# Execution order of the routed expert units rotated, with the staging rows, add-wait table and first weight offset moved to match

A Trainium2 kernel in raw Bass, reviewed for correctness before it was run.

## The reference

~~~python
import numpy as np
import jax
import jax.numpy as jnp
def _softmax(x, axis=-1):
    return jax.nn.softmax(x, axis=axis)
def _gelu(x):
    return jax.nn.gelu(x, approximate=True)
def _silu(x):
    return jax.nn.silu(x)
def _sigmoid(x):
    return jax.nn.sigmoid(x)
def _layernorm(x, axis=-1, eps=1e-05):
    m = jnp.mean(x, axis=axis, keepdims=True)
    v = jnp.var(x, axis=axis, keepdims=True)
    return (x - m) / jnp.sqrt(v + eps)
def _scatter_add(tgt, idx, src, axis=0):
    return tgt.at[idx].add(src)
def _segment_sum(src, seg, n):
    return jax.ops.segment_sum(src, seg, n)
kernel_name = 'mk_seq_preln_d1_jaxref_r4_b359d8'
def setup_inputs(seed: int=0):
    np.random.seed(seed)
    _w = jnp.asarray
    def _L0_attn_setup():
        import jax, jax.numpy as jnp
        import numpy as np
        import math
        N_HEAD = 16
        ROPE_BASE = 10000.0
        def _rope_as_in_source(x):
            B, H, T, hd = x.shape
            theta = 1.0 / ROPE_BASE ** (jnp.arange(0, hd, 2, dtype=jnp.float32) / hd)
            ang = jnp.arange(H, dtype=jnp.float32)[:, None] * theta[None, :]
            cos = jnp.cos(ang)[None, :, None, :]
            sin = jnp.sin(ang)[None, :, None, :]
            xr = x.reshape(B, H, T, hd // 2, 2)
            out = jnp.stack([xr[..., 0] * cos - xr[..., 1] * sin, xr[..., 1] * cos + xr[..., 0] * sin], axis=-1)
            return out.reshape(B, H, T, hd)
        key = jax.random.key(seed)
        ks = jax.random.split(key, 5)
        B, T, C = (2, 512, 256)
        s = 0.02
        return {'x': jax.random.normal(ks[0], (B, T, C), dtype=jnp.float32), 'W_attn': jax.random.normal(ks[1], (C, 3 * C), dtype=jnp.float32) * s, 'b_attn': jnp.zeros((3 * C,), dtype=jnp.float32), 'W_proj': jax.random.normal(ks[2], (C, C), dtype=jnp.float32) * s, 'b_proj': jnp.zeros((C,), dtype=jnp.float32)}
    _L0_attn_in = _L0_attn_setup()
    def _L0_ffn_setup():
        import jax, jax.numpy as jnp
        import numpy as np
        EPS = 1e-05
        LN_EPS = 1e-05
        NUM_EXPERTS = 8
        TOP_K = 2
        HIDDEN = 256
        INTER = 512
        def _swiglu(x, wg, wu, wd):
            return jax.nn.silu(x @ wg) * (x @ wu) @ wd
        key = jax.random.key(seed)
        ks = jax.random.split(key, 10)
        B, S, H, I, E = (8, 1024, HIDDEN, INTER, NUM_EXPERTS)
        std_h = 1.0 / np.sqrt(H)
        std_i = 1.0 / np.sqrt(I)
        return {'x': jax.random.normal(ks[0], (B, S, H), dtype=jnp.float32), 'ln_scale': jnp.ones((H,), dtype=jnp.float32), 'ln_bias': jnp.zeros((H,), dtype=jnp.float32), 'gate_w': jax.random.normal(ks[1], (E, H), dtype=jnp.float32) * 0.01, 'Wg': jax.random.normal(ks[2], (E, H, I), dtype=jnp.float32) * std_h, 'Wu': jax.random.normal(ks[3], (E, H, I), dtype=jnp.float32) * std_h, 'Wd': jax.random.normal(ks[4], (E, I, H), dtype=jnp.float32) * std_i, 'sWg': jax.random.normal(ks[5], (H, I), dtype=jnp.float32) * std_h, 'sWu': jax.random.normal(ks[6], (H, I), dtype=jnp.float32) * std_h, 'sWd': jax.random.normal(ks[7], (I, H), dtype=jnp.float32) * std_i}
    _L0_ffn_in = _L0_ffn_setup()
    _d = {'L0_attn_x': _L0_attn_in['x'], 'L0_attn_W_attn': _L0_attn_in['W_attn'], 'L0_attn_b_attn': _L0_attn_in['b_attn'], 'L0_attn_W_proj': _L0_attn_in['W_proj'], 'L0_attn_b_proj': _L0_attn_in['b_proj'], 'L0_ffn_ln_scale': _L0_ffn_in['ln_scale'], 'L0_ffn_ln_bias': _L0_ffn_in['ln_bias'], 'L0_ffn_gate_w': _L0_ffn_in['gate_w'], 'L0_ffn_Wg': _L0_ffn_in['Wg'], 'L0_ffn_Wu': _L0_ffn_in['Wu'], 'L0_ffn_Wd': _L0_ffn_in['Wd'], 'L0_ffn_sWg': _L0_ffn_in['sWg'], 'L0_ffn_sWu': _L0_ffn_in['sWu'], 'L0_ffn_sWd': _L0_ffn_in['sWd']}
    _x0 = _d['L0_attn_x']
    _d['L0_attn_x'] = jax.random.normal(jax.random.fold_in(jax.random.key(seed), 1), (16, 512, 256), dtype=_x0.dtype)
    del _x0
    return _d
def reference(L0_attn_x, L0_attn_W_attn, L0_attn_b_attn, L0_attn_W_proj, L0_attn_b_proj, L0_ffn_ln_scale, L0_ffn_ln_bias, L0_ffn_gate_w, L0_ffn_Wg, L0_ffn_Wu, L0_ffn_Wd, L0_ffn_sWg, L0_ffn_sWu, L0_ffn_sWd):
    def _L0_attn_ref(x, W_attn, b_attn, W_proj, b_proj):
        import jax, jax.numpy as jnp
        import numpy as np
        import math
        N_HEAD = 16
        ROPE_BASE = 10000.0
        def _rope_as_in_source(x):
            B, H, T, hd = x.shape
            theta = 1.0 / ROPE_BASE ** (jnp.arange(0, hd, 2, dtype=jnp.float32) / hd)
            ang = jnp.arange(H, dtype=jnp.float32)[:, None] * theta[None, :]
            cos = jnp.cos(ang)[None, :, None, :]
            sin = jnp.sin(ang)[None, :, None, :]
            xr = x.reshape(B, H, T, hd // 2, 2)
            out = jnp.stack([xr[..., 0] * cos - xr[..., 1] * sin, xr[..., 1] * cos + xr[..., 0] * sin], axis=-1)
            return out.reshape(B, H, T, hd)
        B, T, C = x.shape
        H = N_HEAD
        hd = C // H
        qkv = x @ W_attn + b_attn
        q, k, v = jnp.split(qkv, 3, axis=2)
        q = q.reshape(B, T, H, hd).transpose(0, 2, 1, 3)
        k = k.reshape(B, T, H, hd).transpose(0, 2, 1, 3)
        v = v.reshape(B, T, H, hd).transpose(0, 2, 1, 3)
        q = _rope_as_in_source(q)
        k = _rope_as_in_source(k)
        att = jnp.einsum('bhqd,bhkd->bhqk', q, k) * (1.0 / math.sqrt(hd))
        causal = jnp.tril(jnp.ones((T, T), dtype=bool))
        att = jnp.where(causal[None, None, :, :], att, -jnp.inf)
        att = jax.nn.softmax(att, axis=-1)
        y = jnp.einsum('bhqk,bhkd->bhqd', att, v)
        y = y.transpose(0, 2, 1, 3).reshape(B, T, C)
        return y @ W_proj + b_proj
    def _L0_ffn_ref(x, ln_scale, ln_bias, gate_w, Wg, Wu, Wd, sWg, sWu, sWd):
        import jax, jax.numpy as jnp
        import numpy as np
        EPS = 1e-05
        LN_EPS = 1e-05
        NUM_EXPERTS = 8
        TOP_K = 2
        HIDDEN = 256
        INTER = 512
        def _swiglu(x, wg, wu, wd):
            return jax.nn.silu(x @ wg) * (x @ wu) @ wd
        B, S, H = x.shape
        xf = x.reshape(-1, H)
        mu = jnp.mean(xf, axis=-1, keepdims=True)
        var = jnp.var(xf, axis=-1, keepdims=True)
        xn = (xf - mu) * jax.lax.rsqrt(var + LN_EPS) * ln_scale + ln_bias
        logits = xn @ gate_w.T
        probs = jax.nn.softmax(logits, axis=-1)
        tk_probs, tk_idx = jax.lax.top_k(probs, TOP_K)
        tk_probs = tk_probs / (jnp.sum(tk_probs, axis=-1, keepdims=True) + EPS)
        onehot = tk_idx[..., None] == jnp.arange(NUM_EXPERTS)[None, None, :]
        w = jnp.sum(tk_probs[..., None] * onehot.astype(tk_probs.dtype), axis=1)
        out = _swiglu(xf, sWg, sWu, sWd)
        for e in range(NUM_EXPERTS):
            out = out + w[:, e:e + 1] * _swiglu(xf, Wg[e], Wu[e], Wd[e])
        return out.reshape(B, S, H)
    x = L0_attn_x
    x = x + _L0_attn_ref(_layernorm(x, axis=-1), L0_attn_W_attn, L0_attn_b_attn, L0_attn_W_proj, L0_attn_b_proj)
    x = x + _L0_ffn_ref(_layernorm(x, axis=-1), L0_ffn_ln_scale, L0_ffn_ln_bias, L0_ffn_gate_w, L0_ffn_Wg, L0_ffn_Wu, L0_ffn_Wd, L0_ffn_sWg, L0_ffn_sWu, L0_ffn_sWd)
    return x
_drawn_inputs = setup_inputs
def setup_inputs(seed=0):
    import zlib
    import numpy as np
    out = dict(_drawn_inputs(seed))
    spreads = {'L0_attn_b_attn': (0.0, 0.1),
     'L0_attn_b_proj': (0.0, 0.1),
     'L0_ffn_ln_scale': (1.0, 0.2),
     'L0_ffn_ln_bias': (0.0, 0.1)}
    factors = {}
    for name, (base, spread) in spreads.items():
        noise = np.random.default_rng([zlib.crc32(name.encode()), seed]).standard_normal(out[name].shape)
        drawn = base * np.exp(spread * noise) if base else spread * noise
        out[name] = jnp.asarray(drawn.astype(out[name].dtype))
    for name, factor in factors.items():
        out[name] = (out[name] * factor).astype(out[name].dtype)
    return out
~~~

## The kernel before

This version passed the check below.

Parts that the change does not touch are left out, as marked.

~~~python
from contextlib import ExitStack
import numpy as np
import concourse.bass as bass
from concourse import mybir
F32 = mybir.dt.float32
F32R = mybir.dt.float32r
F16 = mybir.dt.float16
BF16 = mybir.dt.bfloat16
I32 = mybir.dt.int32
ALU = mybir.AluOpType
ACT = mybir.ActivationFunctionType
AX_X = mybir.AxisListType.X
RMAX = bass.bass_isa.ReduceOp.max
P = 128
EPS = 1e-5
X_SCALE = 2048.0
SHIFT_UNIT = 32768.0
MASKED = -1e30
ROWS_AHEAD = 4
GATHERED = 8
class Count:
    def __init__(self, sem):
        self.sem, self.base, self.n = sem, 0, 0
    def link(self, engine, instruction):
        instruction.then_inc(self.sem, 1)
        self.n += 1
        engine.wait_ge(self.sem, self.base + self.n)
def some(value):
    return not isinstance(value, int) or value > 0
def build(nc, x, w_attn, b_attn, w_proj, b_proj, ln_scale, ln_bias, gate_w, Wg, Wu, Wd, sWg, sWu, sWd, rope, out):
    NTOK, C = x.shape
    T = 512
    NB = NTOK // T
    NT = T // P
    H = 16
    HD = C // H
    GH = 4
    NG = H // GH
    UN = 5
    LOADS = 12 * 16
    MROWS = 2 * 16
    KR = 48
    E = Wg.shape[0]
    HID = Wg.shape[2]
    TILES = NTOK // P
    BLOCKS = (2 * NTOK + E * (P - 1)) // P
    DBL = NTOK // P
    SINGLE = BLOCKS - 2 * DBL
    UNITS = DBL + SINGLE
    APART = DBL // (SINGLE + 1)
    assert SINGLE == E - 1 and DBL == APART * (SINGLE + 1)
    CC, HC = C // P, HID // P
    WG, WU, WD = 0, 2 * CC * HID, 4 * CC * HID
    SLOT = 4 * CC * HID + 2 * HC * C
    def scratch(name, shape, dt):
        return nc.dram_tensor(name, shape, dt, kind="Internal").ap()
# ... lines 57 to 63 left out
    with ExitStack() as ctx:
        def sb(name, shape, dt):
            return ctx.enter_context(nc.sbuf_tensor(name, shape, dt))
        ctx_a = ctx.enter_context(ExitStack())
        def sb_a(name, shape, dt):
            return ctx_a.enter_context(nc.sbuf_tensor(name, shape, dt))
        def sem(name):
            return ctx.enter_context(nc.semaphore(name))
        pair_s = ctx.enter_context(nc.psum_tensor("pair_s", [P, 2, 512], F32))
        pair_t = ctx.enter_context(nc.psum_tensor("pair_t", [P, 2, 512], F32))
        bank = [pair_s[:, 0], pair_s[:, 1], pair_t[:, 0], pair_t[:, 1]]
        bank += [ctx.enter_context(nc.psum_tensor(f"bank{i}", [P, 512], F32)) for i in range(4, 8)]
# ... lines 76 to 143 left out
        xtl = [x_in[:, k].rearrange("p t c -> p (t c)").bitcast(F16).rearrange("p (c n) -> p c n", c=2 * CC)
               for k in range(2)]
        xtl.append(xn[:].rearrange("p t c -> p (t c)").bitcast(F16).rearrange("p (c n) -> p c n", c=2 * CC))
        xtl += [qkh, qkl, qkf[:].rearrange("p i t -> p (i t)").bitcast(F16).rearrange("p (c n) -> p c n", c=2 * CC)]
        ctx_a.close()
# ... lines 149 to 154 left out
        hth2, htl2 = (early[:, 2 * HID * k:2 * HID * (k + 1)].bitcast(F16).rearrange(
            "p (a c n) -> p a c n", a=2, c=HC) for k in (1, 2))
        ysb = sb("ysb", [P, ROWS_AHEAD + 1, C], F32)
        x1t = sb("x1t", [P, ROWS_AHEAD, C], F32)
        spare = wbuf[:, (E - 1) * SLOT:]
        xtl_end = spare[:, 0:2 * CC * 4 * P].rearrange("p (c n) -> p c n", c=2 * CC)
# ... lines 161 to 180 left out
        one_from = sb("one_from", [P, 1], F32)
        slot_f = sb("slot_f", [P, 2, TILES], F32)
        slot_i = sb("slot_i", [P, 2, TILES], I32)
        row_i = sb("row_i", [P, 3, 2, TILES], I32)
        dest_i = sb("dest_i", [P, TILES, 2], I32)
        tok_w = sb("tok_w", [P, TILES, 2, 2], I32)
        tok_rows = sb("tok_rows", [P, BLOCKS, 2], I32)
        no_tok = sb("no_tok", [P, BLOCKS, 2], I32)
        row_w = sb("row_w", [P, BLOCKS], F32)
        unit_cmp = sb("unit_cmp", [1, UNITS, E - 1], F32)
        unit_f = sb("unit_f", [1, UNITS], F32)
        unit_off = sb("unit_off", [1, UNITS], I32)
        one_cmp = sb("one_cmp", [1, SINGLE + 1, E - 1], F32)
        one_f = sb("one_f", [1, 3, SINGLE + 1], F32)
        spilt = sb("spilt", [1, 1], F32)
        dbl_new = sb("dbl_new", [1, DBL, E - 1], F32)
        dbl_first = sb("dbl_first", [1, DBL], F32)
        blk_f = sb("blk_f", [1, DBL, 2], F32)
        blk_turn = sb("blk_turn", [1, 2 * DBL], F32)
        blk_wait = sb("blk_wait", [1, 2 * DBL], I32)
        ps_x, ps_l = bank[3], bank[5]
        ps_x16 = ps_x[:].bitcast(F16)
        ps_r = bank[5]
        ps_gate, ps_up, ps_down = (bank[0], bank[2]), (bank[1], bank[7]), (bank[4], bank[6])
        names = ("k_filled const_in w_in x_in0 x_in1 res_in ops0 ops1 qks0 qks1 "
                 "pool_const attn_w qk_topped biascols scales_done "
                 "xn_done shift_done xnT_in xh_done xl_done qk_in qkf_done qkh_done qkl_done v_in v_done "
                 "s_in max_done m_in m_done mrow_in t_in exp_done sel_done pv_in o_done "
                 "ot_in y_done yT_in yT_done pr_in x1_done xb_done "
                 "var_done rstd_done varb_done rstdb_done xf_done hi_done lo_done "
                 "x1_out0 x1_out1 xhl_out0 xhl_out1 dve_link pool_link "
                 "shw_in shsplit_done misc_in bconst rowg0 rowg1 rowg2 rowg3 rowg4 rowg5 rowg6 rowg7 x1t_in0 x1t_in1 x1t_in2 x1t_in3 w_exp "
                 "g_in sg_done u_in h_done hh_done hl_done yp_in y_out "
                 "y_st0 y_st1 y_st2 y_st3 lg_in top_in topped wmax_done whi_done wlo_done gprep gsum sums_taken peak_in peak_out "
                 "stats_taken x1_taken route_var route_rstd exp_in exp_out sel_ready totals_in totals_taken ranks_in slots_done "
                 "zero_st scattered0 scattered1 scattered2 rows_in blk_done added0 added1 added2 added3 added4 spare_st "
                 "lrow_in0 lrow_in1 lrow_in2 lrow_in3 lrow_in4 lrow_in5 lrow_in6 xtr_in0 xtr_in1 xts_in0 xts_in1 xts_in2 xts_in3 row_w_done "
                 "weights_done pool_passed sp_passed dve_passed").split()
        S = {n: sem(n) for n in names}
# ... lines 220 to 224 left out
        XN_BANK, QK_BANK, V_BANK = (ps_q, ps_y), (ps_s[0], ps_s[1], ps_o, ps_q), ps_t
        LOADS_AT, FIRST_AT, SCALE_AT, SECOND_AT = 2, 8, 17, 18
        EXP_AT, TOTALS_AT, RANKS_AT, SCATTERS_AT = 4, 4, 5, 15
        LAG, MAXIMA, M_ROWS, M_SP, O_OUT = 8, 0, 1, 2, 3
        MIX = (0, 2, 2, 3)
        XN_T, XN_HIGH, XN_LOW = ((0, 1), (0, 2)), ((0, 1), (0, 2)), ((0, 1), (0, 3))
        QK, QK_ROWS = ((0, 4), (1, 4), (2, 4), (3, 1)), ((1, 0), (2, 0), (3, 0), (3, 4))
        QK_HIGH, QK_LOW = ((1, 1), (2, 1), (3, 1), (0, 0)), ((1, 2), (2, 2), (3, 3), (0, 1))
        V_PROJ, V_PROJ_B, VALUES = ((1, 2), (2, 1)), ((1, 3), (2, 1)), ((1, 3), (2, 3))
        QK_STORE, QK_LOAD = ((2, 3), (0, 2)), ((2, 3), (0, 3))
        STATS, VARIANCE, RSTD, SHIFT = ((1, 0), (1, 2)), (1, 4), (1, 4), (2, 1)
        NORMALISE = ((2, 2), (2, 3), (2, 3), (3, 3))
        O_T = ((1, 4), (2, 2), (3, 2), (0, 1))
        DIVIDE = ((2, 1), (2, 2), (3, 2), (0, 2))
        Y_T, Y_OUT = ((2, 3), (0, 3)), ((3, 1), (0, 4))
        PROJ, PROJ_B = ((3, 3), (1, 1)), ((3, 4), (1, 1))
        X_BIAS = ((1, 4), (2, 0), (2, 3), (2, 4))
        X1, X1_STATS, X1_VARIANCE = ((3, 4), (1, 1)), ((0, 0), (1, 2)), ((0, 4), (2, 4))
        RSTD_B, ROWS = ((0, 4), (3, 0)), ((1, 3), (3, 1))
        HIGH, LOW = ((1, 4), (3, 1)), ((2, 0), (3, 3))
        XRES, ROWS_OUT = (1, 2), ((2, 2), (3, 4))
        PREP_MAX, PREP_TOP, PREP_SPREAD, PREP_SCALE, PREP_SUM, PREP_TAKE = (0, 4), (1, 0), (1, 1), (1, 1), (1, 2), (1, 3)
        PREP_HIGH, PREP_LOW = ((1, 2), (1, 3), (1, 4)), ((1, 3), (1, 4), (2, 0))
        def head_lag(table, j):
            return 0 if table[j] >= O_T[0] else 1
        def half_lag(j, *tables):
            lag, before = head_lag(PROJ_B, j), PROJ_B[j]
# ... lines 252 to 254 left out
            assert lag < 2
            return lag
        STEPS = (X1, X1_STATS, X1_VARIANCE, RSTD_B, ROWS, HIGH, LOW, ROWS_OUT)
        def heads_here(at, table, b, prev, prev2):
            return [(j, b - 1 - head_lag(table, j)) for j in range(len(table))
                    if table[j] == at and (prev2 if head_lag(table, j) else prev)]
        def halves_here(at, table, b, prev, prev2):
            before = STEPS[:[table is t for t in STEPS].index(True) + 1]
            return [(j, b - 1 - half_lag(j, *before)) for j in range(2)
                    if table[j] == at and (prev2 if half_lag(j, *before) else prev)]
        def batches(engine, body):
# ... lines 266 to 278 left out
        row_gathered = [S[f"rowg{k}"] for k in range(GATHERED)]
        y_added = [S[f"added{k}"] for k in range(ROWS_AHEAD + 1)]
        y_stored = [S[f"y_st{k}"] for k in range(ROWS_AHEAD)]
        x1_loaded = [S[f"x1t_in{k}"] for k in range(ROWS_AHEAD)]
        scattered = [S[f"scattered{k}"] for k in range(3)]
        xtl_loaded = [S[f"lrow_in{k}"] for k in range(7)]
        N_SH = TILES
        SH_UNITS = TILES // 2
        DRAIN = [(NB, g, s) for g in range(NG) for s in range(UN)][9:] + [
            (NB + 1, g, s) for g in range(NG) for s in range(UN)]
        PAIRS = 2 * (NB - 1)
        assert len(DRAIN) > PAIRS
        def drain_slot(b, g, s):
            return DRAIN.index((b, g, s)) if (b, g, s) in DRAIN else PAIRS + 1
        def columns_of(q):
            return (0, 16) if q == 0 else (6, 16) if q == NB - 1 else (1 + (q - 1) % 5, 16 * ((q - 1) // 5) + 16)
        def expert_parts(n, begin, step):
            return [(m // 3, m % 3) for m in range(step * (n - begin), step * (n - begin) + step) if 0 <= m < 3 * E]
        ORDER = []
        for d in range(DBL):
            ORDER.append((d, 2 * d, 2))
            if d % APART == APART - 1 and d < DBL - 1:
                ORDER.append((DBL + d // APART, 2 * DBL + d // APART, 1))
        assert len(ORDER) == UNITS
        BLOCK_AT = [first + t for _, first, n in ORDER for t in range(n)]
        UNIT_AT = [(q, t) for q, (_, _, n) in enumerate(ORDER) for t in range(n)]
        def unit_size(q):
            return ORDER[q][2] if 0 <= q < UNITS else 0
        def blocks_before(q):
            return sum(n for _, _, n in ORDER[:q])
        def columns_arrived(q):
            return 16 * sum(n for _, _, n in ORDER[q % 2:q + 1:2])
        def y_place(block):
            return (block % ROWS_AHEAD, block // ROWS_AHEAD) if block < 2 * DBL else (ROWS_AHEAD, block - 2 * DBL)
        def power_scale(dve, link, r):
            link.link(dve, nc.vector.tensor_scalar(top[:, r], top[:, r], 1e-9, None, ALU.max))
            link.link(dve, nc.vector.tensor_scalar(top[:, r].bitcast(I32), top[:, r].bitcast(I32), 0x7F800000,
                                                   None, ALU.bitwise_and))
            link.link(dve, nc.vector.reciprocal(inv[:, r], top[:, r]))
            link.link(dve, nc.vector.tensor_scalar(wsc[:, r], inv[:, r], 2.0 ** 14, None, ALU.mult))
        def scale_columns(dve, link, r):
            power_scale(dve, link, r)
            nc.vector.tensor_scalar(silu_s[:, r:r + 1], top[:, r, 0:1], 2.0 ** -25, None, ALU.mult)
            nc.vector.tensor_scalar(h_s[:, r:r + 1], inv[:, r, 0:1], 2.0 ** -28, None, ALU.mult)
            link.link(dve, nc.vector.scalar_tensor_tensor(out=y_s[:, r:r + 1], in0=top[:, r, 0:1],
                                                          scalar=2.0 ** -11, in1=top[:, r, 1:2],
                                                          op0=ALU.mult, op1=ALU.mult))
            link.link(dve, nc.vector.tensor_tensor(y_s[:, r:r + 1], y_s[:, r:r + 1], top[:, r, 2:3], ALU.mult))
            nc.vector.tensor_copy(wsc[:, r, 3:4], wsc[:, r, 0:1]).then_inc(S["wlo_done" if r == 0 else "top_in"], 1)
        MATS = ((WG, CC * HID), (WU, CC * HID), (WD, HC * C))
        block = ctx.enter_context(nc.Block())
        @block.sync
        def _(sp):
            def load_x(b, par):
# ... lines 333 to 388 left out
            def body(b, par, cur, prev, prev2, nxt, nxt2):
# ... lines 390 to 393 left out
                for g in range(NG):
                    G = 4 * b + g
# ... lines 396 to 450 left out
            def residual_rows(n):
                here = n % ROWS_AHEAD
                sp.dma_start(x1t[:, here], x1_d[n * P:(n + 1) * P, :]).then_inc(x1_loaded[here], 16)
            def store(n):
                here = n % ROWS_AHEAD
                sp.wait_ge(S["y_out"], n + 1)
                sp.dma_start(out[n * P:(n + 1) * P, :], ysb[:, here]).then_inc(y_stored[here], 16)
# ... lines 458 to 475 left out
            for u in range(SH_UNITS):
# ... lines 477 to 486 left out
                for n in (2 * u, 2 * u + 1):
                    store(n)
                    if n + ROWS_AHEAD < TILES:
                        residual_rows(n + ROWS_AHEAD)
            for k in range(4, BLOCKS):
                gathered_columns(k)
        @block.gpsimd
        def _(pool):
            link = Count(S["pool_link"])
            nc.gpsimd.memset(wa[:, 2, :], 0.0).then_inc(S["pool_const"], 1)
            link.link(pool, nc.gpsimd.memset(ident[:], 0.0))
            link.link(pool, nc.gpsimd.affine_select(
                out=ident[:], in_=ident[:], compare_op=ALU.not_equal, fill=1.0, base=0,
                pattern=[[-1, P]], channel_multiplier=1))
            nc.gpsimd.tensor_copy(ident_h[:], ident[:])
            nc.gpsimd.memset(one[:], 1.0)
# ... lines 503 to 514 left out
            for half in range(2):
                rows = slice(64 * half, 64 * half + 64)
                for i in range(2):
                    link.link(pool, nc.gpsimd.affine_select(
                        out=mask[rows, i], in_=mask[rows, i], compare_op=ALU.is_ge, fill=MASKED, base=0,
                        pattern=[[-1, 64]], channel_multiplier=1))
                link.link(pool, nc.gpsimd.affine_select(
                    out=mask[rows, 1], in_=mask[rows, 1], compare_op=ALU.not_equal, fill=MASKED, base=-63,
                    pattern=[[0, 64]], channel_multiplier=1))
                link.link(pool, nc.gpsimd.affine_select(
                    out=pick[rows, 0, 0:64], in_=pick[rows, 0, 0:64], compare_op=ALU.not_equal, fill=1.0, base=0,
                    pattern=[[-1, 64]], channel_multiplier=1))
                link.link(pool, nc.gpsimd.affine_select(
                    out=pick[rows, 1, 0:64], in_=pick[rows, 1, 0:64], compare_op=ALU.not_equal, fill=1.0, base=-63,
                    pattern=[[0, 64]], channel_multiplier=1))
                link.link(pool, nc.gpsimd.affine_select(
                    out=pick[rows, 1, 64:127], in_=pick[rows, 1, 64:127], compare_op=ALU.not_equal, fill=1.0, base=0,
                    pattern=[[-1, 63]], channel_multiplier=1))
            nc.gpsimd.sem_inc(S["pool_const"], 1)
            pool.wait_ge(S["pool_const"], 3)
# ... lines 535 to 549 left out
            def select(G, u, half):
# ... lines 551 to 559 left out
                for v in blocks:
                    last = nc.gpsimd.affine_select(out=v, in_=v, compare_op=ALU.is_ge, fill=0.0, base=0,
                                                   pattern=[[0, v.shape[1]], [1, P]], channel_multiplier=-1)
                last.then_inc(S["sel_done"], 1)
            def body(b, par, cur, prev, prev2, nxt, nxt2):
                for g in range(NG):
                    G = 4 * b + g
# ... lines 567 to 595 left out
            pool.wait_ge(S["lo_done"], 2 * NB)
            for stored in (*x1_stored, *xhl_stored):
                pool.wait_ge(stored, 16 * NB)
            pool.wait_ge(S["lg_in"], PAIRS)
            nc.gpsimd.memset(rhalf[:], -0.5)
            nc.gpsimd.memset(zero_h[:], 0.0)
            nc.gpsimd.memset(no_tok[:, :, 1], 0)
            nc.gpsimd.iota(no_tok[:, :, 0], [[0, BLOCKS]], base=NTOK, channel_multiplier=1).then_inc(S["bconst"], 1)
            nc.gpsimd.memset(ones_b[:], 1.0)
            nc.gpsimd.memset(zeros[:], 0.0)
            nc.gpsimd.iota(iota_e[:], [[1, E]], base=0, channel_multiplier=0, allow_small_or_imprecise_dtypes=True)
            nc.gpsimd.iota(iota_j[:], [[P, TILES]], base=0, channel_multiplier=0,
                           allow_small_or_imprecise_dtypes=True)
            for k in range(2):
                nc.gpsimd.iota(tok_w[:, :, k, 0], [[P, TILES]], base=0, channel_multiplier=1)
            link.link(pool, nc.gpsimd.memset(before_b[:], 1.0))
            link.link(pool, nc.gpsimd.affine_select(out=before_b[:], in_=before_b[:], compare_op=ALU.is_gt,
                                                    fill=0.0, base=0, pattern=[[1, P]], channel_multiplier=-1))
            nc.gpsimd.iota(blk_turn[:], [[16, 2 * DBL // ROWS_AHEAD], [0, ROWS_AHEAD]], base=0, channel_multiplier=0,
                           allow_small_or_imprecise_dtypes=True)
            nc.gpsimd.iota(iota_s[:], [[1, SINGLE + 1]], base=-1, channel_multiplier=0,
                           allow_small_or_imprecise_dtypes=True)
            nc.gpsimd.iota(iota_u[:, DBL:], [[1, (SINGLE + 1) // 2], [0, 2]], base=DBL, channel_multiplier=0,
                           allow_small_or_imprecise_dtypes=True)
            nc.gpsimd.iota(iota_u[:, 0:DBL], [[1, DBL]], base=0, channel_multiplier=0,
                           allow_small_or_imprecise_dtypes=True).then_inc(S["bconst"], 1)
            pool.wait_ge(S["bconst"], 2)
            pool.wait_ge(S["route_var"], 1)
            nc.gpsimd.tensor_tensor(rvar[:, 1], rvar[:, 0], rhalf[:], ALU.pow).then_inc(S["route_rstd"], 1)
            pool.wait_ge(S["zero_st"], 16)
            pool.wait_ge(S["slots_done"], 1)
            pool.wait_ge(S["weights_done"], 1)
            def scatter(t):
                pool.wait_ge(S["u_in"], SCATTERS_AT + 2 * t // 3)
                pool.sem_inc(S["pool_passed"], 1)
                if t > 2:
                    pool.wait_ge(scattered[t % 3], 32 * (t // 3))
# ... lines 633 to 642 left out
            def gather(k):
# ... lines 644 to 648 left out
                pool.sem_inc(S["pool_passed"], 1)
                block = BLOCK_AT[k]
                pool.indirect_dma_start(
                    out=xrow[:, k % GATHERED], out_offset=None, in_=xhl_d,
                    in_offset=bass.IndirectOffsetOnAxis(ap=tok_rows[:, block, 0:1], axis=0),
                ).then_inc(row_gathered[k % GATHERED], 16)
            def add(k):
                block = BLOCK_AT[k]
                if k > 1:
                    here, turn = y_place(BLOCK_AT[k - 2])
                    pool.wait_ge(y_added[here], 16 * turn + 16)
                    pool.sem_inc(S["pool_passed"], 1)
                if k > 0:
                    here, turn = y_place(BLOCK_AT[k - 1])
                    before = 16 * turn + 16
                    if ROWS_AHEAD < block < 2 * DBL and BLOCK_AT[k - 1] == block - 1:
                        before = pool.value_load(blk_wait[0:1, block - 1:block], min_val=16, max_val=16 * BLOCKS)
                    pool.wait_ge(y_added[here], before)
                    pool.sem_inc(S["pool_passed"], 1)
                pool.wait_ge(S["y_out"], N_SH + k + 1)
                pool.sem_inc(S["pool_passed"], 1)
                here, _ = y_place(block)
                pool.indirect_dma_start(
                    out=out, out_offset=bass.IndirectOffsetOnAxis(ap=tok_rows[:, block, 0:1], axis=0),
                    in_=ysb[:, here], in_offset=None, compute_op=ALU.add
                ).then_inc(y_added[here], 16)
            for k in range(GATHERED):
                gather(k)
            for stored in y_stored:
                pool.wait_ge(stored, 16 * (TILES // ROWS_AHEAD))
            for q in range(UNITS):
                here = range(blocks_before(q), blocks_before(q + 1))
# ... lines 681 to 683 left out
                for k in here:
                    add(k)
            for k in range(ROWS_AHEAD):
                pool.wait_ge(y_added[k], 16 * (2 * DBL // ROWS_AHEAD))
            pool.wait_ge(y_added[ROWS_AHEAD], 16 * SINGLE)
        @block.scalar
        def _(act):
            def normalise(n, par, t):
# ... lines 692 to 727 left out
            exp_by = act.alloc_register("exp_by")
            act.reg_load(exp_by, exp_scale[0:1, 0:1].bitcast(I32))
            def exponentials(G, u, half):
                if u == 0 and some(G - 1):
# ... lines 732 to 748 left out
            def body(b, par, cur, prev, prev2, nxt, nxt2):
                for g in range(NG):
                    G = 4 * b + g
# ... lines 752 to 844 left out
            for stored in y_stored:
                act.wait_ge(stored, 16 * (TILES // ROWS_AHEAD))
            def result(k):
                block = BLOCK_AT[k]
# ... lines 849 to 852 left out
                nc.scalar.activation(ysb[:, here], ps_down[UNIT_AT[k][1]][:, 0:C], ACT.Copy,
                                     scale=row_w[:, block:block + 1]).then_inc(S["y_out"], 1)
            for q in range(UNITS):
                n, first = unit_size(q), blocks_before(q)
# ... lines 857 to 865 left out
        def _(dve):
# ... lines 867 to 1031 left out
            def prepare_maxima():
# ... lines 1033 to 1043 left out
                nc.vector.tensor_reduce(top[:, 2, 0:1], gs_t[:, 0:CC], mybir.AxisListType.XY, ALU.max,
                                        apply_absolute_value=True).then_inc(S["gprep"], 1)
            def peaks(n, turn, place):
                dve.wait_ge(S["peak_in"], turn)
                link.link(dve, nc.vector.tensor_reduce(peak[0:n, 0:1], place[0:n, 0:P], AX_X, ALU.max))
                nc.vector.tensor_scalar(peak[0:n, 1:1 + n], ident[0:n, 0:n], peak[0:n, 0:1], None, ALU.mult
# ... lines 1050 to 1073 left out
            def body(b, par, cur, prev, prev2, nxt, nxt2):
                for g in range(NG):
                    G = 4 * b + g
# ... lines 1077 to 1117 left out
            V = nc.vector
            ranks = ps_r[:].rearrange("p (t e) -> p t e", e=E)
            inclt = incl[:].rearrange("p e t -> p t e")
            def per_tile(v):
                return v.unsqueeze(2).broadcast_to([P, TILES, E])
            def per_expert(v):
                return v.unsqueeze(1).broadcast_to([P, TILES, E])
            def step(instruction):
                link.link(dve, instruction)
# ... lines 1127 to 1168 left out
            def count_blocks():
# ... lines 1170 to 1181 left out
                V.tensor_tensor(nblk[:, 4], nblk[:, 3], nblk[:, 1], ALU.subtract)
                V.tensor_scalar(one_from[:], nblk[:, 3, E - 1:E], 2.0 * P, 2.0 * P * DBL - P, ALU.mult, ALU.max)
                V.tensor_scalar(nblk[:, 8], nblk[:, 1], 2.0 * P, None, ALU.mult)
                step(V.tensor_tensor(nblk[:, 6], nblk[:, 5], nblk[:, 2], ALU.subtract))
# ... lines 1186 to 1208 left out
            def experts_of_units():
                ends = nblk[0:1, 3, 0:E - 1].unsqueeze(1)
                all_dbl = nblk[0:1, 3, E - 1:E]
                V.tensor_tensor(dbl_new[:], iota_u[:, 0:DBL].unsqueeze(2).broadcast_to([1, DBL, E - 1]),
                                ends.broadcast_to([1, DBL, E - 1]), ALU.is_equal)
                V.tensor_scalar(spilt[:], all_dbl, 2.0, -2.0 * DBL, ALU.mult, ALU.add)
                step(V.tensor_tensor(unit_cmp[:], iota_u[:, 0:UNITS].unsqueeze(2).broadcast_to([1, UNITS, E - 1]),
                                     ends.broadcast_to([1, UNITS, E - 1]), ALU.is_ge))
                V.tensor_reduce(dbl_first[:], dbl_new[:], AX_X, ALU.max)
                V.tensor_scalar(spilt[:], spilt[:], -1.0, None, ALU.max)
                step(V.tensor_reduce(unit_f[:], unit_cmp[:], AX_X, ALU.add))
                V.tensor_scalar(blk_f[:, :, 1], iota_u[:, 0:DBL], all_dbl, None, ALU.is_ge)
                step(V.tensor_scalar(one_f[:, 0], iota_s[:], spilt[:], None, ALU.subtract))
                V.tensor_tensor(blk_f[:, :, 0], blk_f[:, :, 1], dbl_first[:], ALU.max)
                V.tensor_scalar(one_f[:, 1], one_f[:, 0], 0.0, None, ALU.is_lt)
                step(V.tensor_tensor(one_cmp[:], one_f[:, 0].unsqueeze(2).broadcast_to([1, SINGLE + 1, E - 1]),
                                     nblk[0:1, 5, 0:E - 1].unsqueeze(1).broadcast_to([1, SINGLE + 1, E - 1]),
                                     ALU.is_ge))
                V.tensor_tensor(unit_f[:, DBL - 1:], unit_f[:, DBL - 1:], one_f[:, 1], ALU.mult)
                step(V.tensor_reduce(one_f[:, 2], one_cmp[:], AX_X, ALU.add))
                step(V.tensor_tensor(unit_f[:, DBL - 1:], unit_f[:, DBL - 1:], one_f[:, 2], ALU.add))
                V.tensor_scalar(unit_off[:], unit_f[:], float(SLOT), None, ALU.mult)
                flags = blk_f[:].rearrange("o d k -> o (d k)")
                V.scalar_tensor_tensor(out=blk_wait[:, 0:2 * DBL - 1], in0=flags[:, 1:], scalar=16.0,
                                       in1=blk_turn[:, 0:2 * DBL - 1], op0=ALU.mult, op1=ALU.add
                                       ).then_inc(S["blk_done"], 1)
            def deviations():
                dve.wait_ge(S["lo_done"], 2 * NB)
                for stored in (*x1_stored, *xhl_stored):
                    dve.wait_ge(stored, 16 * NB)
                dve.wait_ge(S["lg_in"], PAIRS)
                dve.wait_ge(S["bconst"], 2)
                step(V.tensor_scalar(rvar[:, 0], var_all[:], EPS, None, ALU.add))
                step(V.reciprocal(rvar[:, 1], rvar[:, 0]))
                step(V.tensor_tensor(rvar[:, 0], rvar[:, 1], var_all[:], ALU.mult))
                V.tensor_scalar(rvar[:, 0], rvar[:, 0], EPS, None, ALU.add).then_inc(S["route_var"], 1)
            def first(e, k):
                dve.wait_ge(S["w_exp"], 32 * ((3 * e + k) // 2) + 32)
                off, n = MATS[k]
                link.link(dve, nc.vector.tensor_reduce(
                    top[:, 0, k:k + 1], wraw[:, e + 1, off // 2:off // 2 + n], AX_X, ALU.max,
                    apply_absolute_value=True))
                link.link(dve, nc.vector.tensor_tensor(run3[:, k:k + 1], run3[:, k:k + 1], top[:, 0, k:k + 1],
# ... lines 1252 to 1261 left out
            AFTER = {0: (deviations,), 1: (route_logits, lambda: largest(0, lg)), 2: (lambda: one_hot(0), lambda: largest(1, lg2)),
# ... lines 1263 to 1277 left out
            def result(n):
                here = n % ROWS_AHEAD
                dve.wait_ge(S["yp_in"], n + 1)
                if n >= ROWS_AHEAD:
                    dve.wait_ge(y_stored[here], 16 * (n // ROWS_AHEAD))
                dve.wait_ge(x1_loaded[here], 16 * (n // ROWS_AHEAD) + 16)
                nc.vector.scalar_tensor_tensor(out=ysb[:, here], in0=ps_down[n % 2][:, 0:C], scalar=y_s[:, 1:2],
                                               in1=x1t[:, here], op0=ALU.mult, op1=ALU.add
# ... lines 1286 to 1311 left out
            for q in range(UNITS):
                for hh in range(2):
                    unit_hidden(q + SH_UNITS, hh, P * unit_size(q), 0)
                    unit_low(q + SH_UNITS, q % 2, hh, P * unit_size(q))
        @block.tensor
        def _(pe):
            def transpose_xn(n, c, out=None):
# ... lines 1319 to 1328 left out
            def products(out, pairs):
                n = 3 * len(pairs)
                i = 0
                for (lh, ll), (rh, rl) in pairs:
                    for a, m in ((lh, rh), (lh, rl), (ll, rh)):
                        last = nc.tensor.matmul(out, a, m, start=(i == 0), stop=(i == n - 1))
                        i += 1
                return last
            def project_qk(n, i, out=None):
                if out is not None or i == 0:
# ... lines 1339 to 1487 left out
            def body(b, par, cur, prev, prev2, nxt, nxt2):
                for g in range(NG):
                    G = 4 * b + g
# ... lines 1491 to 1558 left out
            def weights(w, off, k, n, size):
                if w is None:
                    return wsh[:, off + k * n:off + (k + 1) * n], wsh[:, off + size + k * n:off + size + (k + 1) * n]
                return (wbuf[:, bass.ds(w + (off + k * n), n)], wbuf[:, bass.ds(w + (off + size + k * n), n)])
            offset = [pe.alloc_register("offset_even"), pe.alloc_register("offset_odd")]
            offset_down = pe.alloc_register("offset_down")
            def at(register):
                return pe.snap(register, min_val=0, max_val=(E - 1) * SLOT)
            def hidden_half(out, rows, hh, w, begin, off):
                for k in range(2):
                    col = P * (2 * hh + k)
                    i = 0
                    for c in range(CC):
                        high, low = (off + part * CC * HID + c * HID + col for part in range(2))
                        for a, x in ((high, c), (high, CC + c), (low, c)):
# ... lines 1574 to 1576 left out
                            i += 1
                return last
            def unit_hidden(u, rows, hh, w, begin):
                if some(2 * u):
# ... lines 1581 to 1593 left out
            def routed(q):
                par, n, before = q % 2, unit_size(q), unit_size(q - 1)
                begin = at(offset[par])
                pe.wait_ge(xtr_loaded[par], columns_arrived(q))
                for hh in range(2):
                    unit_hidden(q + SH_UNITS, xt2[:, par], hh, P * n, begin)
                if before:
                    pe.reg_mov(offset_down, offset[1 - par])
                if q + 1 < UNITS:
                    after, _, _ = ORDER[q + 1]
                    pe.reg_load(offset[1 - par], unit_off[0:1, after:after + 1])
                if before:
                    unit_down(q + (SH_UNITS - 1), 1 - par, before, blocks_before(q) + (N_SH - before), at(offset_down))
# ... lines 1607 to 1620 left out
                if u == TOTALS_AT:
                    pe.wait_ge(S["sel_ready"], 1)
                    nc.tensor.matmul(ps_r[:], ones_b[:], sel[:].rearrange("p t e -> p (t e)"), start=True, stop=True
                                     ).then_inc(S["totals_in"], 1)
                if u == SCALE_AT - 1:
                    pe.wait_ge(S["wmax_done"], 3 * E)
                    nc.tensor.transpose(ps_r[0:3, 0:P], run3[:], ident[:]).then_inc(S["peak_in"], 1)
                if u == SCALE_AT:
                    pe.wait_ge(S["peak_out"], 2)
                    nc.tensor.matmul(ps_r[:, P:P + 3], ones_f[0:3, :], peak[0:3, 1:4], start=True, stop=True
                                     ).then_inc(S["topped"], 1)
                if u == RANKS_AT:
                    pe.wait_ge(S["totals_taken"], 1)
                    nc.tensor.matmul(ps_r[:], before_b[:], sel[:].rearrange("p t e -> p (t e)"), start=True, stop=True
                                     ).then_inc(S["ranks_in"], 1)
            unit_down(SH_UNITS - 1, (SH_UNITS - 1) % 2, 2, TILES - 2, None)
            pe.wait_ge(S["wlo_done"], 3 * E + 1)
            pe.wait_ge(S["blk_done"], 1)
            pe.reg_load(offset[0], unit_off[0:1, 0:1])
            for q in range(UNITS):
                routed(q)
            tail = unit_size(UNITS - 1)
            unit_down(SH_UNITS + UNITS - 1, (UNITS - 1) % 2, tail, N_SH + BLOCKS - tail, at(offset[(UNITS - 1) % 2]))
def rope_table(heads, hd):
    theta = (1.0 / 10000.0 ** (np.arange(0, hd, 2, dtype=np.float32) / np.float32(hd))).astype(np.float32)
    ang = (np.arange(heads, dtype=np.float32)[:, None] * theta[None, :]).reshape(-1)
    k = np.stack([np.cos(ang), np.sin(ang)]).astype(np.float32)
    return np.concatenate([k * np.float32(hd ** -0.5), k], axis=1)
INPUTS = ["L0_attn_x", "L0_attn_W_attn", "L0_attn_b_attn", "L0_attn_W_proj", "L0_attn_b_proj",
          "L0_ffn_ln_scale", "L0_ffn_ln_bias", "L0_ffn_gate_w", "L0_ffn_Wg", "L0_ffn_Wu", "L0_ffn_Wd",
          "L0_ffn_sWg", "L0_ffn_sWu", "L0_ffn_sWd"]
def kernel(**inputs):
    import concourse.bacc as bacc
    from concourse.bass_utils import run_bass_kernel_spmd
    nc = bacc.Bacc("TRN2", target_bir_lowering=False, num_devices=1)
    shape = inputs["L0_attn_x"].shape
    arrays = {f"in_{name}": np.ascontiguousarray(inputs[name]) for name in INPUTS}
# ... lines 1658 to 1663 left out
    args = [nc.dram_tensor(n, a.shape, mybir.dt.from_np(a.dtype), kind="ExternalInput").ap()
            for n, a in arrays.items()]
    rows = arrays["in_L0_attn_x"].shape[0]
    out = nc.dram_tensor("out_x", (rows + P, shape[-1]), F32, kind="ExternalOutput").ap()
    build(nc, *args, out)
    r = run_bass_kernel_spmd(nc, [arrays], core_ids=[0])
    return r.results[0]["out_x"][:rows].reshape(shape)
~~~

## The change

The routed phase now runs the last double unit first and the other double units after it in their old order, with the single units still spread evenly between them. `y_place` is rotated by two blocks so that the four staging rows of `ysb` are still filled in execution order. The table `blk_turn` is lengthened and read from column 2, so the run-time waits between accumulating scatters follow the new turns. The tensor engine loads its first weight offset from the unit that now leads `ORDER`.

~~~diff
--- before.py
+++ after.py
@@ -195,9 +195,9 @@
         spilt = sb("spilt", [1, 1], F32)
         dbl_new = sb("dbl_new", [1, DBL, E - 1], F32)
         dbl_first = sb("dbl_first", [1, DBL], F32)
         blk_f = sb("blk_f", [1, DBL, 2], F32)
-        blk_turn = sb("blk_turn", [1, 2 * DBL], F32)
+        blk_turn = sb("blk_turn", [1, 2 * DBL + ROWS_AHEAD], F32)
         blk_wait = sb("blk_wait", [1, 2 * DBL], I32)
         ps_x, ps_l = bank[3], bank[5]
         ps_x16 = ps_x[:].bitcast(F16)
         ps_r = bank[5]
@@ -294,12 +294,13 @@
             return (0, 16) if q == 0 else (6, 16) if q == NB - 1 else (1 + (q - 1) % 5, 16 * ((q - 1) // 5) + 16)
         def expert_parts(n, begin, step):
             return [(m // 3, m % 3) for m in range(step * (n - begin), step * (n - begin) + step) if 0 <= m < 3 * E]
         ORDER = []
-        for d in range(DBL):
+        for n in range(DBL):
+            d = (n - 1) % DBL
             ORDER.append((d, 2 * d, 2))
-            if d % APART == APART - 1 and d < DBL - 1:
-                ORDER.append((DBL + d // APART, 2 * DBL + d // APART, 1))
+            if n % APART == APART - 1 and n < DBL - 1:
+                ORDER.append((DBL + n // APART, 2 * DBL + n // APART, 1))
         assert len(ORDER) == UNITS
         BLOCK_AT = [first + t for _, first, n in ORDER for t in range(n)]
         UNIT_AT = [(q, t) for q, (_, _, n) in enumerate(ORDER) for t in range(n)]
         def unit_size(q):
@@ -308,9 +309,12 @@
             return sum(n for _, _, n in ORDER[:q])
         def columns_arrived(q):
             return 16 * sum(n for _, _, n in ORDER[q % 2:q + 1:2])
         def y_place(block):
-            return (block % ROWS_AHEAD, block // ROWS_AHEAD) if block < 2 * DBL else (ROWS_AHEAD, block - 2 * DBL)
+            if block >= 2 * DBL:
+                return ROWS_AHEAD, block - 2 * DBL
+            turn = (block + 2) % (2 * DBL)
+            return turn % ROWS_AHEAD, turn // ROWS_AHEAD
         def power_scale(dve, link, r):
             link.link(dve, nc.vector.tensor_scalar(top[:, r], top[:, r], 1e-9, None, ALU.max))
             link.link(dve, nc.vector.tensor_scalar(top[:, r].bitcast(I32), top[:, r].bitcast(I32), 0x7F800000,
                                                    None, ALU.bitwise_and))
@@ -610,9 +614,9 @@
                 nc.gpsimd.iota(tok_w[:, :, k, 0], [[P, TILES]], base=0, channel_multiplier=1)
             link.link(pool, nc.gpsimd.memset(before_b[:], 1.0))
             link.link(pool, nc.gpsimd.affine_select(out=before_b[:], in_=before_b[:], compare_op=ALU.is_gt,
                                                     fill=0.0, base=0, pattern=[[1, P]], channel_multiplier=-1))
-            nc.gpsimd.iota(blk_turn[:], [[16, 2 * DBL // ROWS_AHEAD], [0, ROWS_AHEAD]], base=0, channel_multiplier=0,
+            nc.gpsimd.iota(blk_turn[:], [[16, 2 * DBL // ROWS_AHEAD + 1], [0, ROWS_AHEAD]], base=0, channel_multiplier=0,
                            allow_small_or_imprecise_dtypes=True)
             nc.gpsimd.iota(iota_s[:], [[1, SINGLE + 1]], base=-1, channel_multiplier=0,
                            allow_small_or_imprecise_dtypes=True)
             nc.gpsimd.iota(iota_u[:, DBL:], [[1, (SINGLE + 1) // 2], [0, 2]], base=DBL, channel_multiplier=0,
@@ -1229,9 +1233,9 @@
                 step(V.tensor_tensor(unit_f[:, DBL - 1:], unit_f[:, DBL - 1:], one_f[:, 2], ALU.add))
                 V.tensor_scalar(unit_off[:], unit_f[:], float(SLOT), None, ALU.mult)
                 flags = blk_f[:].rearrange("o d k -> o (d k)")
                 V.scalar_tensor_tensor(out=blk_wait[:, 0:2 * DBL - 1], in0=flags[:, 1:], scalar=16.0,
-                                       in1=blk_turn[:, 0:2 * DBL - 1], op0=ALU.mult, op1=ALU.add
+                                       in1=blk_turn[:, 2:2 * DBL + 1], op0=ALU.mult, op1=ALU.add
                                        ).then_inc(S["blk_done"], 1)
             def deviations():
                 dve.wait_ge(S["lo_done"], 2 * NB)
                 for stored in (*x1_stored, *xhl_stored):
@@ -1635,9 +1639,9 @@
                                      ).then_inc(S["ranks_in"], 1)
             unit_down(SH_UNITS - 1, (SH_UNITS - 1) % 2, 2, TILES - 2, None)
             pe.wait_ge(S["wlo_done"], 3 * E + 1)
             pe.wait_ge(S["blk_done"], 1)
-            pe.reg_load(offset[0], unit_off[0:1, 0:1])
+            pe.reg_load(offset[0], unit_off[0:1, ORDER[0][0]:ORDER[0][0] + 1])
             for q in range(UNITS):
                 routed(q)
             tail = unit_size(UNITS - 1)
             unit_down(SH_UNITS + UNITS - 1, (UNITS - 1) % 2, tail, N_SH + BLOCKS - tail, at(offset[(UNITS - 1) % 2]))
~~~

## The check

The check is the build for the chip, then a run in the instruction-level simulator with its race detector on. The run must end, and the outputs must be finite and agree with the reference within bounds. The ways it can end:

A. it passes
B. a data race: two accesses to the same memory (SBUF, PSUM or DRAM) that nothing orders, a PSUM bank conflict among them
C. a semaphore race: a wait that different increments can meet, or an increment or clear that is not ordered with a wait and can change what the wait sees
D. deadlock or hang: instructions wait on each other for ever, whether the build finds the cycle, the simulator stops, or the run times out
E. NaN or inf turns up in an output or on the way
F. wrong values: finite, but they differ from the reference by more than the check allows
G. a read of memory that was never written or still holds another tile's data, or an access out of bounds
H. the build refuses the kernel: no space, an operand or instruction that the hardware rules do not allow, or a check of the builder such as low-precision accumulation
I. the chip stops the program with an error

## The review, before the run

The sizes are NTOK = 8192, TILES = 64, E = 8, BLOCKS = 17400 // 128 = 135, DBL = 64, SINGLE = 7, UNITS = 71 and APART = 8. The new `ORDER` starts (63, 126, 2), (0, 0, 2), (1, 2, 2), and so on. `BLOCK_AT` therefore starts 126, 127, 0, 1, 2. Singles still follow n = 7, 15, …, 55, which makes seven, and the length assertion holds.

**Staging rows.** `y_place` gives blocks 126, 127, 0, 1 the turns 0, 1, 2, 3, and block i the turn i + 2. In execution order the doubles take turns 0 to 127, so each of the four rows is used 32 times in order. The final waits of `16 * (2 * DBL // ROWS_AHEAD)` = 512 match. Singles keep row 4 and seven turns. This is safe.

**First weight offset.** `unit_off[0:1, ORDER[0][0]:ORDER[0][0] + 1]` reads column 63, and later units use `ORDER[q + 1]`. The load comes after the `blk_done` wait. This is safe.

**Shapes.** The iota writes 33 × 4 = 132 elements into a tile of 132. `blk_turn[:, 2:2 * DBL + 1]` has 127 columns, the same as `flags[:, 1:]` and `blk_wait[:, 0:2 * DBL - 1]`. Every column read has been written. The table costs 16 more bytes per partition, and whether SBUF is full cannot be seen here.

**Earlier read of `blk_wait`.** The Pool engine used to load it first at k = 5 and now does so at k = 1. By then `add(0)` has waited for `y_out` at N_SH + 1. That increment follows the first routed down product, which the tensor engine issues after its `blk_done` wait. The load is ordered after the Vector write.

**Wait values.** For block i, `blk_wait[i]` is now 16·flag[i + 1] + 16·((i + 2) // 4). For i = 4 to 125 this equals 16 times the turn that `y_place(i)` returns, plus the flag. For block 5 the load reads `blk_wait[4]`, which is 16 or 32, and `y_place(4)` is (2, 1), so it agrees.

The end of the table is different. For i = 126, `y_place` wraps: (126 + 2) % 128 = 0, giving row 0, turn 0. The table does not wrap: `blk_turn[128]` = 16·32 = 512. So `blk_wait[126]` is 512 or 528, where 0 or 16 is wanted.

That entry is used. At k = 1, `block` is 127 and the test `ROWS_AHEAD < block < 2 * DBL and BLOCK_AT[k - 1] == block - 1` is true, because 4 < 127 < 128 and BLOCK_AT[0] = 126. The static value `before = 16 * turn + 16` = 16 is replaced by the loaded one. Pool then executes `pool.wait_ge(y_added[here], before)` on `y_added[0]`.

Only `add(0)` has incremented that semaphore, so it stands at 16. The remaining increments come from later adds in Pool's own program. The whole run gives `y_added[0]` only 512. If the flag of block 127 is set, which happens when fewer than 64 doubles are in use, the target is 528 and is above even that total. With either flag the wait cannot be met.

The bounds `min_val=16, max_val=16 * BLOCKS` (2160) admit both values, so the load raises no complaint. The old order never showed this mismatch, because the unwrapped table matched the unwrapped `y_place`. The guard `ROWS_AHEAD < block` was meant to keep the first turns static, but it tests the block number and not the execution position.

**What follows.** Block 127's add is never issued, so `y_added[1]` stays at 0. ScalarE must wait for that row before it reuses it for block 3. The tensor engine, the Vector engine and the column loads then fill their buffers and stop as well.

**Other adds.** Blocks 0 to 4, the singles and the blocks right after singles use static waits from `y_place`, which are correct. The wait on the add two back is static too, so adds two or more apart stay ordered. The numerics within each block are untouched.

The place that deserves least trust is entry 126 of `blk_wait`, loaded in `add(1)`.

A 3%, B 2%, C 2%, D 89%, E 0.5%, F 1.5%, G 0.5%, H 1%, I 0.5%

Forecast: D

## The result

The version deadlocked.

~~~text
DeadlockException: Deadlock detected!
simulate(): machine quiescent with 6 timeline(s) still parked — deadlock:
  core 0 I-13885: parked on SemWait { wait: SyncWait { sync_type: semaphore, id: 174, ant_name: Some("sg_done"), wait_mode: sem_ge_imm, wait_value: Some(73), wait_reg: None }, receive_overhead_ns: 11 }
  core 0 I-1579: parked on SemWait { wait: SyncWait { sync_type: semaphore, id: 162, ant_name: Some("rowg2"), wait_mode: sem_ge_imm, wait_value: Some(32), wait_reg: None }, receive_overhead_ns: 0 }
  core 0 I-4343: parked on SemWait { wait: SyncWait { sync_type: semaphore, id: 213, ant_name: Some("added0"), wait_mode: sem_ge_reg, wait_value: None, wait_reg: Some("Pool_tmp_load_blk_wait_4333") }, receive_overhead_ns: 8 }
  core 0 I-48305: parked on SemWait { wait: SyncWait { sync_type: semaphore, id: 180, ant_name: Some("y_out"), wait_mode: sem_ge_imm, wait_value: Some(70), wait_reg: None }, receive_overhead_ns: 12 }
  core 0 I-9355: parked on SemWait { wait: SyncWait { sync_type: semaphore, id: 214, ant_name: Some("added1"), wait_mode: sem_ge_imm, wait_value: Some(16), wait_reg: None }, receive_overhead_ns: 8 }
  core 0 I-9357: parked on DeviceAcquire { device: Engine { engine: Activation, component: WAIT_STAGE }, role: OTHER, parts: DeviceParts { mask: 65535, mode: 0 } }
  Core 0: PL waits for an instruction of its own.
  Core 0: PL is stuck at I-4343 (EventSemaphore, just before kernel.py:675): added0 (Sem213) is 16 and must be >= 528. PL I-4395 (DMACopy, kernel.py:675) would add 16, but comes 30 instructions after this wait, on the same engine; 30 more instructions would add to it.
  Core 0: SP is stuck at I-1579 (DmaTransposeAnt, kernel.py:478): rowg2 (Sem162) is 16 and must be >= 32. PL I-4353 (DMACopy, kernel.py:655) would add 16, but comes 6 instructions after I-4343, where PL is stuck; 15 more instructions would add to it.
  Core 0: DVE is stuck at I-13885 (EventSemaphore, just before kernel.py:1274): sg_done (Sem174) is 72 and must be >= 73. ACT I-9358 (Activation, kernel.py:827) would add 1, but comes 2 instructions after I-9355, where ACT is stuck; 133 more instructions would add to it.
  Core 0: PE is stuck at I-48305 (FusedRegOps, just before kernel.py:1338): y_out (Sem180) is 69 and must be >= 70. ACT I-9355 (Activation, kernel.py:857) would add 1, but ACT is stuck at it; 129 more instructions would add to it.
[cut]
~~~

## The repair

A later version passed the same check. Against the failing version:

~~~diff
--- before.py
+++ after.py
@@ -659,19 +659,19 @@
             def add(k):
                 block = BLOCK_AT[k]
                 if k > 1:
                     here, turn = y_place(BLOCK_AT[k - 2])
                     pool.wait_ge(y_added[here], 16 * turn + 16)
                     pool.sem_inc(S["pool_passed"], 1)
                 if k > 0:
                     here, turn = y_place(BLOCK_AT[k - 1])
                     before = 16 * turn + 16
-                    if ROWS_AHEAD < block < 2 * DBL and BLOCK_AT[k - 1] == block - 1:
+                    if turn > 0 and block < 2 * DBL and BLOCK_AT[k - 1] == block - 1:
                         before = pool.value_load(blk_wait[0:1, block - 1:block], min_val=16, max_val=16 * BLOCKS)
                     pool.wait_ge(y_added[here], before)
                     pool.sem_inc(S["pool_passed"], 1)
                 pool.wait_ge(S["y_out"], N_SH + k + 1)
                 pool.sem_inc(S["pool_passed"], 1)
                 here, _ = y_place(block)
                 pool.indirect_dma_start(
                     out=out, out_offset=bass.IndirectOffsetOnAxis(ap=tok_rows[:, block, 0:1], axis=0),
                     in_=ysb[:, here], in_offset=None, compute_op=ALU.add
~~~

## Why

The change makes the last double unit run first. `d = (n - 1) % DBL` with DBL = 64 gives d = 63 on the first trip, so `BLOCK_AT` begins 126, 127, 0, 1, 2, 3. `y_place` is rotated with a wrap: `turn = (block + 2) % (2 * DBL)` sends block 126 to row 0, turn 0.

The wait table is shifted but not wrapped. `in1=blk_turn[:, 2:2 * DBL + 1]` pairs entry 126 of `blk_wait` with `blk_turn[128]`. The lengthened iota fills that column with 16·32 = 512. Entry 126 is therefore 512 plus 16 times the flag of block 127.

The test in `add` lets that entry through. At k = 1, `block` is 127 and `ROWS_AHEAD < block < 2 * DBL and BLOCK_AT[k - 1] == block - 1` holds. The static value 16 is replaced by the loaded one, and Pool waits on `y_added[0]`.

The tool prints the number: "added0 (Sem213) is 16 and must be >= 528". So the flag was set, which by `blk_f[:, :, 1]` means fewer than 64 doubles were in use.

In code order, the 16 comes from `add(0)`, before the wait. Every other increment of that semaphore comes from a Pool add after the wait. The tool counts one such DMA and "30 more instructions", which makes 31. Then 16 + 31·16 = 512, below 528. The target lies beyond the whole run's total, and Pool waits on its own later instructions besides.

The other engines follow:
- **ScalarE** waits for `added1` to reach 16. `y_out` stands at 69 = 64 + 5, so it is at k = 5, block 3, which `y_place` puts in row 1, turn 1. The only earlier routed block in that row is block 127, whose add comes after Pool's blocked wait.
- **TensorE** waits for `y_out` to reach 70, which that ScalarE instruction would bring.
- **VectorE** waits for `sg_done` at 73, from a ScalarE activation two instructions after the one that is stuck.
- **SP** waits for `rowg2` at 32, from a Pool gather six instructions after Pool's wait.

The repair changes one condition: `ROWS_AHEAD < block` becomes `turn > 0`, where `turn` belongs to the preceding block. For block 126 the turn is 0, so `before` stays at 16, exactly what `add(0)` supplies. This cures the fault: 16 demands that the previous add has finished, which is the stronger requirement under either flag.

In the old layout the two tests agreed, since (block − 1) // 4 ≥ 1 exactly when block > 4. After the rotation the block number no longer stood for the turn.

The wrong value stays in entry 126, but no printed line reads it: only block 127 follows block 126. The repaired test also moves blocks 3 and 4 from static to loaded waits, since blocks 2 and 3 now have turn 1. Their entries are 16 or 32 and are right; this part has nothing to do with the hang. The rotated `ORDER`, `y_place`, the longer iota and the new first `reg_load` all stayed in the version that passed.

Wrapping the table instead would give 0 or 16 in entry 126, and 0 falls outside `min_val=16`; not run. With the flag clear the target would be 512, which is still out of reach at that point in Pool's program; this follows from the code and was not run.

## On a chip

A chip would hang as well: Pool waits for 528 on a semaphore whose increments in the whole program add up to 512, and 496 of those are issued by Pool after the wait. This rests on the code's own counts and on the Trainium skill's page "Debugging Trainium Hangs", which lists unsatisfiable semaphore waits as a cause of hangs; no chip run is shown.

## The review in hindsight

The review named the fault and the letter. The step that decided it was not stopping at the range where the table and `y_place` agree: after "For i = 4 to 125 this equals 16 times the turn that `y_place(i)` returns", it worked out i = 126 apart, found 0 on one side and 512 on the other, and then showed that the entry is read because `BLOCK_AT[0]` is 126 and 127 passes the guard.

It gave 512 or 528, compared both with the 16 available and with the total of 512, and tied 528 to the flag of block 127. The run printed 16 against 528. Its statement that ScalarE would stop at block 3 on `y_added[1]` also matches, since `y_out` at 69 puts ScalarE at k = 5.

Its remark that the guard "tests the block number and not the execution position" points at the very condition the repair rewrote. No real flaw appears in the deciding argument.

## What to carry to other kernels

When an execution order is rotated, list every expression that used an item's number as a stand-in for its position or turn, guards included, and evaluate each at the item that wraps round. A table that is shifted and a function that wraps can agree everywhere except at the entries that wrap, so compute those entries, and the first and last, of both. For each semaphore, compare the wait's target with the increments issued before it and with the total of the run; a target above the total, or one met only by later instructions of the waiting engine, can never be reached.
